# Respacing the late binarised-x groups (step, turn, copy, product, copy-out) across the units of block 0

A Trainium2 kernel in raw Bass, reviewed for correctness before it was run.

## The reference

~~~python
import numpy as np
import jax
import jax.numpy as jnp
def _softmax(x, axis=-1):
    return jax.nn.softmax(x, axis=axis)
def _gelu(x):
    return jax.nn.gelu(x, approximate=True)
def _silu(x):
    return jax.nn.silu(x)
def _sigmoid(x):
    return jax.nn.sigmoid(x)
def _layernorm(x, axis=-1, eps=1e-05):
    m = jnp.mean(x, axis=axis, keepdims=True)
    v = jnp.var(x, axis=axis, keepdims=True)
    return (x - m) / jnp.sqrt(v + eps)
def _scatter_add(tgt, idx, src, axis=0):
    return tgt.at[idx].add(src)
def _segment_sum(src, seg, n):
    return jax.ops.segment_sum(src, seg, n)
kernel_name = 'mk_adj_resnorm_d1_adj_r2_64b2d9'
def setup_inputs(seed: int=0):
    np.random.seed(seed)
    _w = jnp.asarray
    def _rec_inputs():
        import jax
        import jax.numpy as jnp
        _gk = jax.random.key(seed)
        x = -0.0002928 + 1 * jax.random.normal(jax.random.fold_in(_gk, 1), (8192, 256), jnp.float32)
        _a = jax.random.bernoulli(jax.random.fold_in(_gk, 2), 0.000244141, (8192, 8192))
        _a = jnp.logical_or(_a, jnp.eye(8192, dtype=bool))
        _af = _a.astype(jnp.float32)
        _af = _af * jax.random.uniform(jax.random.fold_in(_gk, 3), (8192, 8192), jnp.float32, 0.05, 1)
        adj = _af
        return (x, adj)
    x, adj = _rec_inputs()
    def _L0_gnn_setup():
        import jax, jax.numpy as jnp
        import numpy as np
        def _bin_sign(v):
            return jnp.sign(v)
        def _bin_sign_z(v):
            return jnp.maximum(jnp.sign(v), 0.0)
        key = jax.random.key(seed)
        k1, k2, k3 = jax.random.split(key, 3)
        N, D_IN, D_OUT = (4096, 256, 256)
        x = jax.random.normal(k1, (N, D_IN), dtype=jnp.float32)
        support = jax.random.uniform(k2, (N, N), dtype=jnp.float32)
        weight = jax.random.normal(k3, (D_OUT, D_IN), dtype=jnp.float32)
        return {'x': x, 'support': support, 'weight': weight}
    _L0_gnn_all = _L0_gnn_setup()
    _L0_gnn_in = {k: v for k, v in _L0_gnn_all.items() if k in ('weight',)}
    del _L0_gnn_all
    return {'x': x, 'adj': adj, 'L0_gnn_weight': _L0_gnn_in['weight']}
def reference(x, adj, L0_gnn_weight):
    import jax
    import jax.numpy as jnp
    def _L0_gnn_ref(x, support, weight):
        import jax, jax.numpy as jnp
        import numpy as np
        def _bin_sign(v):
            return jnp.sign(v)
        def _bin_sign_z(v):
            return jnp.maximum(jnp.sign(v), 0.0)
        bw = _bin_sign(weight)
        ba = _bin_sign_z(x)
        xw = ba @ bw.T
        out = support @ xw
        return jax.nn.relu(out)
    x = _layernorm(x + _L0_gnn_ref(x, adj, L0_gnn_weight), axis=-1)
    return x
_drawn_inputs = setup_inputs
def setup_inputs(seed=0):
    import zlib
    import numpy as np
    out = dict(_drawn_inputs(seed))
    spreads = {}
    factors = {}
    for name, (base, spread) in spreads.items():
        noise = np.random.default_rng([zlib.crc32(name.encode()), seed]).standard_normal(out[name].shape)
        drawn = base * np.exp(spread * noise) if base else spread * noise
        out[name] = jnp.asarray(drawn.astype(out[name].dtype))
    for name, factor in factors.items():
        out[name] = (out[name] * factor).astype(out[name].dtype)
    return out
~~~

## The kernel before

This version passed the check below.

~~~python
import concourse.bass as bass
from concourse import mybir
from contextlib import ExitStack
P = 128
Q = 32
G = P // Q
BANK = 512
def build(nc, x, adj, w, out):
    f32, f32r, bf16 = mybir.dt.float32, mybir.dt.float32r, mybir.dt.bfloat16
    ALU = mybir.AluOpType
    ACT = mybir.ActivationFunctionType
    N, D = x.shape
    MB = BANK
    NT = MB // Q
    MT = MB // P
    NBLK = N // MB
    PAIRS = NBLK // 2
    DH = D // P
    SLOTS = 4
    CH = 8
    KC = N // CH
    KG = KC // G
    KB = KG // Q
    UK = 2
    UE = UK * MB
    UPC = KB // UK
    UB = CH * UPC
    UP = 2 * UB
    RING = 6
    V_UNITS = 10
    TP = 4
    EPS = 1e-5
    UPP = 2
    PARTS = UB // UPP
    XPARTS = 8
    XK = CH * KB // XPARTS
    GK = 4
    GROUPS = CH * KB // GK
    UPG = GK // UK
    EARLY = 10
    TURNED = UPP
    STEP_BUFS = 2
    def late(g, delay):
        return 3 * (g - EARLY) + delay
    STEP, TURN, COPY, XW, XW_COPY = 0, 1, 3, 3, 7
    assert all(late(g, XW_COPY) < g * UPG for g in range(EARLY, GROUPS))
    PIECES = [(NBLK - 1, range(0, MT // 2)), (NBLK, range(MT // 2, MT))]
    kinds = ["V" if n % UB * V_UNITS % UB < V_UNITS else "P" for n in range(UP)]
    per_pair = {k: kinds.count(k) for k in "PV"}
    assert per_pair["P"] % TP == 0 and "VV" not in "".join(kinds + kinds[:1])
    def known_met(value):
        return isinstance(value, int) and value <= 0
    def in_pair(n):
        return kinds[:n].count(kinds[n])
    def ordinal(q, n):
        return q * per_pair[kinds[n]] + in_pair(n)
    def ring_slot(n):
        s = n % RING
        return s, n - RING if n >= RING else max(m for m in range(UP) if m % RING == s) - UP
    adj_v = adj.rearrange("(q h t i) (c g k) -> q h c g i t k", h=2, t=NT, i=Q, c=CH, g=G)
    x_turn = x.rearrange("(c g b j) d -> c g j b d", c=CH, g=G, b=KB)
    x_rows = x.rearrange("(q h m p) d -> q h p m d", h=2, m=MT, p=P)
    out_rows = out.rearrange("(q h m p) d -> q h p m d", h=2, m=MT, p=P)
    w_rows = w.rearrange("(a p) i -> p a i", p=P)
    ctx = ExitStack()
    with ctx:
        def sb(name, shape, dt):
            return ctx.enter_context(nc.sbuf_tensor(name, shape, dt))
        def sem(name):
            return ctx.enter_context(nc.semaphore(name))
        with nc.sbuf_tensor("x_sb", [P, CH * KB, D], f32) as x_sb:
            pass
        xw = sb("xw", [P, CH * KB, D], f32r)
        raw = sb("raw", [P, SLOTS, NT * KG], f32)
        turned = sb("turned", [P, TP, UE], f32)
        hi = sb("hi", [P, RING, UE], f32r)
        lo = sb("lo", [P, RING, UE], f32r)
        rows = sb("rows", [P, MT, D], f32)
        relu = sb("relu", [P, DH, MB], f32)
        ident = sb("ident", [P, P], f32)
        ident_b = sb("ident_b", [P, P], bf16)
        stats = sb("stats", [P, MT, 6], f32)
        mv = sb("mv", [P, MT, 2], f32)
        std = sb("std", [P, MT], f32)
        rstd = sb("rstd", [P, MT], f32)
        shift = sb("shift", [P, MT], f32)
        eps = sb("eps", [P, 1], f32)
        flat = [t.rearrange("p a b -> p (a b)") for t in (relu[:], rows[:])]
        step_x = flat[0].bitcast(bf16).rearrange("p (s k d) -> p s k d", s=STEP_BUFS, k=GK)
        step_xT = flat[1].bitcast(bf16).rearrange("p (s k a n) -> p s k a n", s=2, k=GK, a=DH)
        w_sb, w_neg = (flat[1][:, i * DH * D:(i + 1) * DH * D].rearrange("p (a i) -> p a i", a=DH) for i in range(2))
        sign_w = sb("sign_w", [P, DH, D], bf16)
        sign_wT = sb("sign_wT", [P, DH, D], bf16)
        ps = ctx.enter_context(nc.psum_tensor("ps", [P, 8 * BANK], f32))
        acc = [[ps[:, (2 * h + a) * BANK:(2 * h + a + 1) * BANK] for a in range(DH)] for h in range(2)]
        back = ps[:, 6 * BANK:8 * BANK].rearrange("p (m d) -> p m d", m=MT)
        turned_v = ps[:, 4 * BANK:6 * BANK]
        ps_xw = [ps[:, 2 * b * BANK:2 * (b + 1) * BANK].rearrange("p (k d) -> p k d", k=GK) for b in range(2)]
        xw_buf = [g % 2 if g < EARLY else 1 for g in range(GROUPS)]
        ps_xT = [ps[:, b * BANK:(b + 1) * BANK].bitcast(bf16).rearrange("p (k a n) -> p k a n", k=GK, a=DH)
                 for b in (6, 7)]
        ps_wT = ps[:, 4 * BANK:5 * BANK].bitcast(bf16)[:, 0:DH * D].rearrange("p (a d) -> p a d", a=DH)
        w_loaded = sem("w_loaded")
        x_loaded = [sem(f"x_loaded{i}") for i in range(XPARTS)]
        parts_loaded = [sem(f"parts_loaded{i}") for i in range(PARTS)]
        adj_loaded = [sem(f"adj_loaded{s}") for s in range(SLOTS)]
        rows_loaded = sem("rows_loaded")
        rows_stored = sem("rows_stored")
        zeroed = sem("zeroed")
        idents_made = sem("idents_made")
        w_negs = sem("w_negs")
        signs_made = sem("signs_made")
        signs_turned = sem("signs_turned")
        signs_copied = sem("signs_copied")
        steps_made = sem("steps_made")
        steps_turned = sem("steps_turned")
        steps_copied = sem("steps_copied")
        late_steps_copied = sem("late_steps_copied")
        xw_made = sem("xw_made")
        xw_copied = sem("xw_copied")
        units_turned = sem("units_turned")
        his_made = sem("his_made")
        p_los_made = sem("p_los_made")
        v_los_made = sem("v_los_made")
        units_used = sem("units_used")
        first_halves = sem("first_halves")
        relus_made = sem("relus_made")
        relus_turned = sem("relus_turned")
        sums_made = sem("sums_made")
        stats_made = sem("stats_made")
        mvs_made = sem("mvs_made")
        stds_made = sem("stds_made")
        rstds_made = sem("rstds_made")
        shifts_made = sem("shifts_made")
        blocks_done = sem("blocks_done")
        last_piece_done = sem("last_piece_done")
        block = ctx.enter_context(nc.Block())
        LOWER, UPPER = range(0, G // 2), range(G // 2, G)
        IN_TURNS = [g for both in zip(LOWER, UPPER) for g in both]
        def start_chunk(eng, q, h, c, quadrants):
            dst = raw[:, c % SLOTS, :].rearrange("p (t k) -> p t k", t=NT)
            for g in quadrants:
                eng.dma_start(dst[g * Q:(g + 1) * Q], adj_v[q, h, c, g]).then_inc(adj_loaded[c % SLOTS], 16)
        @block.sync
        def _(sp):
            sp.dma_start(w_sb, w_rows).then_inc(w_loaded, 16)
            def load_x(i):
                c, k = i * XK // KB, i * XK % KB
                for g in IN_TURNS:
                    sp.dma_start(x_sb[g * Q:(g + 1) * Q, i * XK:(i + 1) * XK],
                                 x_turn[c, g, :, k:k + XK]).then_inc(x_loaded[i], 16)
            def load_part(i):
                c, u = i * UPP // UPC, i * UPP % UPC
                k0, k1 = u * UK * Q, (u + UPP) * UK * Q
                dst = raw[:, c % SLOTS, :].rearrange("p (t k) -> p t k", t=NT)
                if c >= SLOTS:
                    sp.wait_ge(units_turned, (c - SLOTS) * UPC + u + UPP)
                for g in IN_TURNS:
                    sp.dma_start(dst[g * Q:(g + 1) * Q, :, k0:k1],
                                 adj_v[0, 0, c, g, :, :, k0:k1]).then_inc(parts_loaded[i], 16)
            def load_chunk(q, h, c):
                n = (q * 2 + h) * CH + c
                sp.wait_ge(units_turned, (n - SLOTS + 1) * UPC)
                start_chunk(sp, q, h, c, LOWER)
            def block_before(q, h):
                return (q, 0) if h else (q - 1, 1)
            def store_rows(q, h):
                sp.wait_ge(blocks_done, q * 2 + h + 1)
                sp.dma_start(out_rows[q, h], rows[:]).then_inc(rows_stored, 16)
            def load_rows(q, h):
                b = q * 2 + h
                if known_met(b):
                    sp.wait_ge(xw_made, GROUPS)
                else:
                    sp.wait_ge(rows_stored, b * 16)
                sp.dma_start(rows[:], x_rows[q, h]).then_inc(rows_loaded, 16)
            def load_block_0():
                early = EARLY * GK // XK
                for i in range(early - 1):
                    load_x(i)
                for i in range(PARTS):
                    for j in range(early, XPARTS):
                        if late(j * XK // GK, STEP) == i * UPP:
                            load_x(j)
                    load_part(i)
                    if i == 0:
                        load_x(early - 1)
            def load_block(q, h):
                for c in range(CH):
                    load_chunk(q, h, c)
                    if c == 2 and not known_met(q * 2 + h - 1):
                        store_rows(*block_before(*block_before(q, h)))
                    if c == 3:
                        load_rows(*block_before(q, h))
            load_block_0()
            load_block(0, 1)
            with sp.Fori(1, PAIRS) as q:
                for h in range(2):
                    load_block(q, h)
            store_rows(PAIRS - 1, 0)
            load_rows(PAIRS - 1, 1)
            for b, ms in PIECES:
                if b == NBLK - 1:
                    sp.wait_ge(blocks_done, NBLK)
                else:
                    sp.wait_ge(last_piece_done, 1)
                sp.dma_start(out_rows[PAIRS - 1, 1, :, ms[0]:ms[-1] + 1],
                             rows[:, ms[0]:ms[-1] + 1]).then_inc(rows_stored, 16)
            sp.wait_ge(rows_stored, (NBLK - 1 + len(PIECES)) * 16)
        @block.gpsimd
        def _(pool):
            pool.memset(ident[:], 0.0).then_inc(zeroed, 1)
            pool.memset(ident_b[:], 0.0).then_inc(zeroed, 1)
            pool.memset(eps[:], EPS).then_inc(idents_made, 1)
            pool.wait_ge(zeroed, 2)
            for m in (ident, ident_b):
                pool.affine_select(out=m[:], in_=m[:], compare_op=ALU.not_equal, fill=1.0, base=0,
                                   pattern=[[-1, P]], channel_multiplier=1).then_inc(idents_made, 1)
            def pair(q):
                for n in range(UP):
                    if kinds[n] != "P":
                        continue
                    t = in_pair(n) % TP
                    s, _ = ring_slot(n)
                    pool.wait_ge(his_made, q * UP + n + 1)
                    pool.tensor_tensor(lo[:, s], turned[:, t], hi[:, s].bitcast(f32),
                                       ALU.subtract).then_inc(p_los_made, 1)
            pair(0)
            with pool.Fori(1, PAIRS) as q:
                pair(q)
        @block.scalar
        def _(act):
            def copy_late_step(n):
                act.wait_ge(steps_turned, n + 1)
                act.wait_ge(xw_made, n - 1)
                act.activation(step_xT[:, n % 2], ps_xT[n % 2], ACT.Copy).then_inc(late_steps_copied, 1)
            def copy_xw(n):
                act.wait_ge(xw_made, n + 1)
                act.activation(xw[:, n * GK:(n + 1) * GK], ps_xw[xw_buf[n]], ACT.Copy).then_inc(xw_copied, 1)
            def make_hi(q, n):
                s, prev = ring_slot(n)
                act.wait_ge(units_turned, q * UP + n + 1)
                if not known_met(q * UP + prev + 1):
                    act.wait_ge(units_used, q * UP + prev + 1)
                t = in_pair(n)
                src = turned[:, t % TP] if kinds[n] == "P" else turned_v
                act.activation(hi[:, s], src, ACT.Copy).then_inc(his_made, 1)
            def make_relu(q, h):
                b = q * 2 + h
                act.wait_ge(first_halves, b + 1)
                if not known_met(b):
                    act.wait_ge(relus_turned, b * MT)
                for a in range(DH):
                    if a == 1:
                        act.wait_ge(units_used, (b + 1) * UB)
                    act.activation(relu[:, a], acc[h][a], ACT.Relu).then_inc(relus_made, 1)
            def make_std(b, ms):
                act.wait_ge(mvs_made, b + 1)
                act.activation(std[:, ms], mv[:, ms, 1], ACT.Sqrt, bias=eps[:]).then_inc(stds_made, 1)
            def normalise(b, m, last):
                act.wait_ge(shifts_made, b + 1)
                done = act.activation(rows[:, m], rows[:, m], ACT.Identity,
                                      bias=shift[:, m:m + 1], scale=rstd[:, m:m + 1])
                if last:
                    done.then_inc(blocks_done, 1)
            def ending(q, h, u):
                if u == RING - 1:
                    make_relu(q, h)
                if u == 18:
                    make_std(q * 2 + h, slice(0, MT))
                if 22 <= u < 22 + MT:
                    normalise(q * 2 + h, u - 22, u - 22 == MT - 1)
            def load_chunk_after(q, n):
                later, c = divmod(n // UPC + SLOTS, 2 * CH)
                in_block_0 = known_met(q) and n // UPC + SLOTS < CH
                beyond_the_end = isinstance(q, int) and q + later >= PAIRS
                if n % UPC == UPC - 1 and not in_block_0 and not beyond_the_end:
                    start_chunk(act, q + later, c // CH, c % CH, UPPER)
            def pair(q):
                for n in range(UP):
                    if not (known_met(q) and n < TURNED):
                        make_hi(q, n)
                        load_chunk_after(q, n)
                    for g in range(EARLY, GROUPS):
                        if known_met(q) and n == late(g, COPY):
                            copy_late_step(g)
                        if known_met(q) and n == late(g, XW_COPY):
                            copy_xw(g)
                    if n < UB and not known_met(q):
                        ending(q - 1, 1, n)
                    if n >= UB:
                        ending(q, 0, n - UB)
            act.wait_ge(idents_made, 3)
            for g in range(EARLY - XK // GK):
                copy_xw(g)
            for n in range(TURNED):
                make_hi(0, n)
            for g in range(EARLY - XK // GK, EARLY):
                copy_xw(g)
            pair(0)
            with act.Fori(1, PAIRS - 1) as q:
                pair(q)
            pair(PAIRS - 1)
            make_relu(PAIRS - 1, 1)
            for b, ms in PIECES:
                make_std(b, slice(ms[0], ms[-1] + 1))
            b, ms = PIECES[0]
            for m in ms:
                normalise(b, m, m == ms[-1])
        @block.vector
        def _(dve):
            dve.wait_ge(w_loaded, 16)
            dve.tensor_scalar(w_neg, w_sb, 0.0, None, ALU.is_lt).then_inc(w_negs, 1)
            dve.wait_ge(w_negs, 1)
            dve.scalar_tensor_tensor(out=sign_w[:], in0=w_sb, scalar=0.0, in1=w_neg,
                                     op0=ALU.is_gt, op1=ALU.subtract).then_inc(signs_made, 1)
            def make_step(n):
                dve.wait_ge(x_loaded[n * GK // XK], G * 16)
                if n >= STEP_BUFS:
                    dve.wait_ge(steps_turned, n - STEP_BUFS + 1)
                dve.tensor_scalar(step_x[:, n % STEP_BUFS], x_sb[:, n * GK:(n + 1) * GK], 0.0, None,
                                  ALU.is_gt).then_inc(steps_made, 1)
            def copy_step(n):
                dve.wait_ge(steps_turned, n + 1)
                if n >= 2:
                    dve.wait_ge(xw_made, n - 1)
                dve.tensor_copy(step_xT[:, n % 2], ps_xT[n % 2]).then_inc(steps_copied, 1)
            dve.wait_ge(signs_turned, 1)
            dve.tensor_copy(sign_wT[:], ps_wT).then_inc(signs_copied, 1)
            def turn(q, n):
                h, c, u = n // UB, n % UB // UPC, n % UPC
                s = c % SLOTS
                if known_met(q) and n < UB:
                    if n % UPP == 0:
                        dve.wait_ge(parts_loaded[n // UPP], G * 16)
                elif u == 0:
                    dve.wait_ge(adj_loaded[s], ((q * 2 + h - 1) * (CH // SLOTS) + c // SLOTS + 1) * G * 16)
                t = in_pair(n)
                if known_met(q) and n == 0:
                    dve.wait_ge(signs_copied, 1)
                if kinds[n] == "P":
                    dst = turned[:, t % TP]
                    if not known_met(ordinal(q, n) - TP + 1):
                        dve.wait_ge(p_los_made, ordinal(q, n) - TP + 1)
                else:
                    dst = turned_v
                    if not known_met(ordinal(q, n)):
                        dve.wait_ge(v_los_made, ordinal(q, n))
                src = raw[:, c % SLOTS, :].rearrange("p (t k j) -> p k t j", t=NT, j=Q)[:, u * UK:(u + 1) * UK]
                dve.transpose(dst.rearrange("p (k t j) -> p k t j", k=UK, j=Q), src).then_inc(units_turned, 1)
            def make_lo(q, n):
                s, _ = ring_slot(n)
                dve.wait_ge(his_made, q * UP + n + 1)
                dve.tensor_tensor(lo[:, s], turned_v[:, :],
                                  hi[:, s].bitcast(f32), ALU.subtract).then_inc(v_los_made, 1)
            def add_rows(ms):
                dve.tensor_tensor(rows[:, ms], back[:, ms], rows[:, ms], ALU.add).then_inc(sums_made, 1)
            def make_stats(b, m):
                dve.wait_ge(sums_made, b + 1)
                dve.bn_stats(stats[:, m], rows[:, m]).then_inc(stats_made, 1)
            def make_mv(m):
                return dve.bn_aggr(mv[:, m], stats[:, m])
            def make_rstd(b, ms):
                dve.wait_ge(stds_made, b + 1)
                dve.reciprocal(rstd[:, ms], std[:, ms]).then_inc(rstds_made, 1)
            def make_shift(b, ms):
                dve.wait_ge(rstds_made, b + 1)
                dve.scalar_tensor_tensor(out=shift[:, ms], in0=mv[:, ms, 0], scalar=-1.0, in1=rstd[:, ms],
                                         op0=ALU.mult, op1=ALU.mult).then_inc(shifts_made, 1)
            def ending(q, h, u):
                b, whole = q * 2 + h, slice(0, MT)
                if u == 13:
                    dve.wait_ge(relus_turned, (b + 1) * MT)
                    dve.wait_ge(rows_loaded, (b + 1) * 16)
                    add_rows(whole)
                if u == 14:
                    for m in range(MT):
                        make_stats(b, m)
                if u == 15:
                    dve.wait_ge(stats_made, (b + 1) * MT)
                if u == 16:
                    for m in range(MT):
                        last = make_mv(m)
                    last.then_inc(mvs_made, 1)
                if u == 20:
                    make_rstd(b, whole)
                if u == 21:
                    make_shift(b, whole)
            def pair(q):
                for n in range(UP):
                    for g in range(EARLY, GROUPS):
                        if known_met(q) and n == late(g, STEP):
                            make_step(g)
                    if not (known_met(q) and n < TURNED):
                        turn(q, n)
                    if n and kinds[n - 1] == "V" and not (known_met(q) and n < TURNED):
                        make_lo(q, n - 1)
                    if n < UB and not known_met(q):
                        ending(q - 1, 1, n)
                    if n >= UB:
                        ending(q, 0, n - UB)
            make_step(0)
            for g in range(1, EARLY):
                if g == EARLY - XK // GK:
                    copy_step(g - 1)
                    for n in range(TURNED):
                        turn(0, n)
                    for n in range(TURNED - 1):
                        if kinds[n] == "V":
                            make_lo(0, n)
                make_step(g)
                if g != EARLY - XK // GK:
                    copy_step(g - 1)
            copy_step(EARLY - 1)
            assert kinds[-1] == "P"
            pair(0)
            with dve.Fori(1, PAIRS) as q:
                pair(q)
            dve.wait_ge(rows_loaded, NBLK * 16)
            for b, ms in PIECES:
                dve.wait_ge(relus_turned, (NBLK - 1) * MT + ms[-1] + 1)
                add_rows(slice(ms[0], ms[-1] + 1))
                for m in ms:
                    make_stats(b, m)
                dve.wait_ge(stats_made, (NBLK - 1) * MT + ms[-1] + 1)
                for m in ms:
                    last = make_mv(m)
                last.then_inc(mvs_made, 1)
            b, ms = PIECES[0]
            make_rstd(b, slice(ms[0], ms[-1] + 1))
            make_shift(b, slice(ms[0], ms[-1] + 1))
            b, ms = PIECES[1]
            make_rstd(b, slice(ms[0], ms[-1] + 1))
            dve.wait_ge(rstds_made, b + 1)
            for m in ms:
                last = dve.tensor_scalar(rows[:, m], rows[:, m], mv[:, m, 0:1], rstd[:, m:m + 1],
                                         ALU.subtract, ALU.mult)
            last.then_inc(last_piece_done, 1)
        @block.tensor
        def _(pe):
            pe.wait_ge(idents_made, 3)
            pe.wait_ge(signs_made, 1)
            for a in range(DH):
                for i in range(DH):
                    last = pe.transpose(ps_wT[:, i, a * P:(a + 1) * P], sign_w[:, a, i * P:(i + 1) * P], ident_b[:])
            last.then_inc(signs_turned, 1)
            def wait_step_copied(n):
                if n < EARLY:
                    pe.wait_ge(steps_copied, n + 1)
                else:
                    pe.wait_ge(late_steps_copied, n + 1 - EARLY)
            def turn_step(n):
                pe.wait_ge(steps_made, n + 1)
                if n >= 2:
                    wait_step_copied(n - 2)
                for k in range(GK):
                    for i in range(DH):
                        last = pe.transpose(ps_xT[n % 2][:, k, i], step_x[:, n % STEP_BUFS, k, i * P:(i + 1) * P],
                                            ident_b[:])
                last.then_inc(steps_turned, 1)
            def make_xw(n):
                wait_step_copied(n)
                if n >= 2:
                    pe.wait_ge(xw_copied, max(m for m in range(n) if xw_buf[m] == xw_buf[n]) + 1)
                for k in range(GK):
                    for i in range(DH):
                        last = pe.matmul(ps_xw[xw_buf[n]][:, k], step_xT[:, n % 2, k, i], sign_wT[:, i],
                                         start=(i == 0), stop=(i == DH - 1))
                last.then_inc(xw_made, 1)
            turn_step(0)
            pe.wait_ge(signs_copied, 1)
            for g in range(1, EARLY):
                if g == EARLY - XK // GK:
                    make_xw(g - 1)
                turn_step(g)
                if g != EARLY - XK // GK:
                    make_xw(g - 1)
            make_xw(EARLY - 1)
            def use_unit(q, n):
                h, u = n // UB, n % UB
                s, _ = ring_slot(n)
                if known_met(q) and n == 0:
                    pe.wait_ge(xw_copied, EARLY)
                if known_met(q) and n < UB and n % UPG == 0 and n // UPG >= EARLY:
                    pe.wait_ge(xw_copied, n // UPG + 1)
                if u == 0 and not known_met(q):
                    pe.wait_ge(relus_made, ((q - 1) * 2 + h + 1) * DH)
                pe.wait_ge(p_los_made if kinds[n] == "P" else v_los_made, ordinal(q, n) + 1)
                def product(k, a, part):
                    step = u * UK + k
                    return pe.matmul(acc[h][a], xw[:, step, a * P:(a + 1) * P], part[:, s, k * MB:(k + 1) * MB],
                                     start=(step == 0 and part is hi), stop=(step == CH * KB - 1 and part is lo))
                if u == UB - 1:
                    for a in range(DH):
                        for k in range(UK):
                            for part in (hi, lo):
                                last = product(k, a, part)
                        if a == 0:
                            last.then_inc(first_halves, 1)
                else:
                    for k in range(UK):
                        for a in range(DH):
                            for part in (hi, lo):
                                last = product(k, a, part)
                last.then_inc(units_used, 1)
            def turn_back(q, h):
                if not known_met(q * 2 + h):
                    pe.wait_ge(sums_made, q * 2 + h)
                for a in range(DH):
                    pe.wait_ge(relus_made, (q * 2 + h) * DH + a + 1)
                    for m in range(MT):
                        last = pe.transpose(back[:, m, a * P:(a + 1) * P], relu[:, a, m * P:(m + 1) * P],
                                            ident[:])
                        if a == DH - 1:
                            last.then_inc(relus_turned, 1)
            BACK_AT = 4
            def pair(q):
                for n in range(UP):
                    for g in range(EARLY, GROUPS):
                        if known_met(q) and n == late(g, TURN):
                            turn_step(g)
                        if known_met(q) and n == late(g, XW):
                            make_xw(g)
                    use_unit(q, n)
                    if n == BACK_AT and not known_met(q):
                        turn_back(q - 1, 1)
                    if n == UB + BACK_AT:
                        turn_back(q, 0)
            pair(0)
            with pe.Fori(1, PAIRS) as q:
                pair(q)
            turn_back(PAIRS - 1, 1)
_INS = ['x', 'adj', 'L0_gnn_weight']
_OUTS = [((8192, 256), 'float32')]
def kernel(**inputs):
    import numpy as _np
    import concourse.bacc as _bacc
    from concourse import mybir as _mybir
    from concourse.bass_utils import run_bass_kernel_spmd as _run
    nc = _bacc.Bacc("TRN2", target_bir_lowering=False, num_devices=1)
    arrays, args = {}, []
    for name in _INS:
        a = _np.ascontiguousarray(inputs[name])
        arrays[f"in_{name}_dram"] = a
        args.append(nc.dram_tensor(f"in_{name}_dram", a.shape, _mybir.dt.from_np(a.dtype), kind="ExternalInput").ap())
    for i, (shape, dtype) in enumerate(_OUTS):
        dt = _mybir.dt.from_np(_np.dtype(dtype))
        args.append(nc.dram_tensor(f"out_{i}_dram", shape, dt, kind="ExternalOutput").ap())
    build(nc, *args)
    r = _run(nc, [arrays], core_ids=[0])
    got = tuple(r.results[0][f"out_{i}_dram"] for i in range(len(_OUTS)))
    return got[0]
~~~

## The change

The ten early groups of (x > 0) @ sign(w).T are made before the main loop, and the last six are interleaved with the first units of block 0. The change spaces those six groups four units apart instead of three. It also moves each stage's delay except `TURN`, so the step falls in the same unit as its transpose and the copy of the transposed step comes three units later. This should spread the extra Vector, Scalar and Tensor work more evenly while every group still lands in `xw` before its first use, which the assert on `late(g, XW_COPY) < g * UPG` checks.

~~~diff
--- before.py
+++ after.py
@@ -40,10 +40,10 @@
     EARLY = 10
     TURNED = UPP
     STEP_BUFS = 2
     def late(g, delay):
-        return 3 * (g - EARLY) + delay
-    STEP, TURN, COPY, XW, XW_COPY = 0, 1, 3, 3, 7
+        return 4 * (g - EARLY) + delay
+    STEP, TURN, COPY, XW, XW_COPY = 1, 1, 4, 4, 8
     assert all(late(g, XW_COPY) < g * UPG for g in range(EARLY, GROUPS))
     PIECES = [(NBLK - 1, range(0, MT // 2)), (NBLK, range(MT // 2, MT))]
     kinds = ["V" if n % UB * V_UNITS % UB < V_UNITS else "P" for n in range(UP)]
     per_pair = {k: kinds.count(k) for k in "PV"}
~~~

## The check

The check is the build for the chip, then a run in the instruction-level simulator with its race detector on. The run must end, and the outputs must be finite and agree with the reference within bounds. The ways it can end:

A. it passes
B. a data race: two accesses to the same memory (SBUF, PSUM or DRAM) that nothing orders, a PSUM bank conflict among them
C. a semaphore race: a wait that different increments can meet, or an increment or clear that is not ordered with a wait and can change what the wait sees
D. deadlock or hang: instructions wait on each other for ever, whether the build finds the cycle, the simulator stops, or the run times out
E. NaN or inf turns up in an output or on the way
F. wrong values: finite, but they differ from the reference by more than the check allows
G. a read of memory that was never written or still holds another tile's data, or an access out of bounds
H. the build refuses the kernel: no space, an operand or instruction that the hardware rules do not allow, or a check of the builder such as low-precision accumulation
I. the chip stops the program with an error

## The review, before the run

Constants: UB=32, UP=64, UPP=2, UPG=2, GK=4, XK=8, XPARTS=8, PARTS=16, GROUPS=16, EARLY=10.

**New schedule, g = 10..15.**
- STEP and TURN fall at units 1, 5, 9, 13, 17, 21.
- COPY and XW fall at 4, 8, …, 24.
- XW_COPY falls at 8, 12, …, 28.
- The assert holds; the tightest case is g=15, with 28 < 30.

**Other users of `late`.** Vector, Scalar and Tensor test `n == late(...)` with n stepping by one, so any integer is reached. The Sync queue tests it differently, in `load_block_0`:

`if late(j * XK // GK, STEP) == i * UPP: load_x(j)`

Here `i * UPP` takes only the even values 0, 2, …, 30.
- Before the change, j = 5, 6, 7 (g = 10, 12, 14) gave 0, 6, 12, which matched i = 0, 3, 6.
- Now they give 4·0+1 = 1, 4·2+1 = 9 and 4·4+1 = 17. All are odd, so none ever matches.

The first loop issues `load_x(0..3)` and the `i == 0` branch issues `load_x(4)`. Nothing else calls `load_x`, so x parts 5, 6 and 7 are never loaded. `x_loaded[5..7]` have no increment anywhere.

**Consequence.** Vector at n=1 runs `make_step(10)`, which waits `dve.wait_ge(x_loaded[n * GK // XK], G * 16)`. That is `x_loaded[5] >= 64`, and the semaphore stays at 0. The other queues then stop:
- **Vector** has turned units 0 and 1 only, so `units_turned` stays at 2 and `steps_made` at 10.
- **Tensor** uses unit 0. At n=1 `turn_step(10)` comes before `use_unit` and waits `steps_made >= 11`.
- **Scalar** stops in `make_hi(0, 2)` on `units_turned >= 3`.
- **GpSimd** makes the lo of unit 1 (kind P), then waits for `his_made >= 3` for unit 2, also P.
- **Sync** passes part 8, which needs `units_turned >= 2`, and stops at part 9, which needs 4.

No queue can release another. The Trainium skill's page on debugging hangs lists an unsatisfiable semaphore wait as a basic cause of a kernel-level hang. The wait stands before the read, so the unloaded part of `x_sb` is never read and no NaN or stale value appears first.

**Checked and found safe, apart from that:**
- Early groups: groups 0..9 need `x_loaded[0..4]`. Each gets 4 DMAs × 16 = 64, and their code is untouched.
- `step_x` reuse: `make_step(n)` waits `steps_turned >= n - 1`. With STEP and TURN in one unit, Tensor simply waits on `steps_made`, so there is no race and no cycle.
- `step_xT` reuse: `copy_late_step(n)` waits `xw_made >= n - 1`, so the buffer's previous group has been multiplied.
- `ps_xT` reuse: `turn_step(n)` waits for the copy of group n-2.
- `ps_xw[1]` reuse: `make_xw(g)` waits `xw_copied >= g`. At unit 8 Scalar's ascending loop runs `copy_xw(10)` before `copy_late_step(11)`. `copy_xw(10)` needs the product Tensor issues at unit 4, so there is no cycle.
- Banks 2–3: the last late copy is at unit 28, and `acc[1]` starts at unit 32. Tensor waits `xw_copied >= 16` at unit 30.
- `xw` over `x_sb`: the storage is shared, but group g is overwritten only after its step, transpose and product.
- `rows` over `step_xT`: the first `load_rows` waits `xw_made >= GROUPS`. `relu` over `step_x` is first written in unit 37, long after the last step.
- Shapes, dtypes, SBUF space and numerics are unchanged.

The place that deserves least trust is the equality in `load_block_0`, which silently requires even STEP times. The assert does not cover it.

Chances: A 1%, B 1%, C 0.5%, D 95.5%, E 0.5%, F 0.5%, G 0.5%, H 0.4%, I 0.1%.

Forecast: D.

## The result

The version deadlocked.

~~~text
DeadlockException: Deadlock detected!
simulate(): machine quiescent with 20 timeline(s) still parked — deadlock:
  core 0 I-111: parked on SemWait { wait: SyncWait { sync_type: semaphore, id: 143, ant_name: Some("units_turned"), wait_mode: sem_ge_imm, wait_value: Some(4), wait_reg: None }, receive_overhead_ns: 0 }
  core 0 I-1910: parked on SemWait { wait: SyncWait { sync_type: semaphore, id: 106, ant_name: Some("x_loaded5"), wait_mode: sem_ge_imm, wait_value: Some(64), wait_reg: None }, receive_overhead_ns: 11 }
  core 0 I-2822: parked on SemWait { wait: SyncWait { sync_type: semaphore, id: 137, ant_name: Some("steps_made"), wait_mode: sem_ge_imm, wait_value: Some(11), wait_reg: None }, receive_overhead_ns: 12 }
  core 0 I-478: parked on SemWait { wait: SyncWait { sync_type: semaphore, id: 144, ant_name: Some("his_made"), wait_mode: sem_ge_imm, wait_value: Some(3), wait_reg: None }, receive_overhead_ns: 35 }
  core 0 I-480: parked on DeviceAcquire { device: Engine { engine: Pool, component: WAIT_STAGE }, role: OTHER, parts: DeviceParts { mask: 65535, mode: 0 } }
  core 0 I-482: parked on DeviceAcquire { device: Engine { engine: Pool, component: WAIT_STAGE }, role: OTHER, parts: DeviceParts { mask: 65535, mode: 0 } }
  core 0 I-484: parked on DeviceAcquire { device: Engine { engine: Pool, component: WAIT_STAGE }, role: OTHER, parts: DeviceParts { mask: 65535, mode: 0 } }
  core 0 I-486: parked on DeviceAcquire { device: Engine { engine: Pool, component: WAIT_STAGE }, role: OTHER, parts: DeviceParts { mask: 65535, mode: 0 } }
  core 0 I-488: parked on DeviceAcquire { device: Engine { engine: Pool, component: WAIT_STAGE }, role: OTHER, parts: DeviceParts { mask: 65535, mode: 0 } }
  core 0 I-490: parked on DeviceAcquire { device: Engine { engine: Pool, component: WAIT_STAGE }, role: OTHER, parts: DeviceParts { mask: 65535, mode: 0 } }
  core 0 I-492: parked on DeviceAcquire { device: Engine { engine: Pool, component: WAIT_STAGE }, role: OTHER, parts: DeviceParts { mask: 65535, mode: 0 } }
  core 0 I-494: parked on DeviceAcquire { device: Engine { engine: Pool, component: WAIT_STAGE }, role: OTHER, parts: DeviceParts { mask: 65535, mode: 0 } }
  core 0 I-502: parked on DeviceAcquire { device: Engine { engine: Pool, component: ISSUE_QUEUE }, role: OTHER, parts: DeviceParts { mask: 65535, mode: 0 } }
  core 0 I-776: parked on SemWait { wait: SyncWait { sync_type: semaphore, id: 143, ant_name: Some("units_turned"), wait_mode: sem_ge_imm, wait_value: Some(3), wait_reg: None }, receive_overhe
~~~

## The repair

A later version passed the same check. Against the failing version:

~~~diff
--- before.py
+++ after.py
@@ -37,12 +37,12 @@
     GK = 4
     GROUPS = CH * KB // GK
     UPG = GK // UK
-    EARLY = 10
+    EARLY = 8
     TURNED = UPP
     STEP_BUFS = 2
     def late(g, delay):
-        return 4 * (g - EARLY) + delay
-    STEP, TURN, COPY, XW, XW_COPY = 1, 1, 4, 4, 8
+        return 3 * (g - EARLY) + delay
+    STEP, TURN, COPY, XW, XW_COPY = 0, 1, 3, 2, 6
     assert all(late(g, XW_COPY) < g * UPG for g in range(EARLY, GROUPS))
     PIECES = [(NBLK - 1, range(0, MT // 2)), (NBLK, range(MT // 2, MT))]
     kinds = ["V" if n % UB * V_UNITS % UB < V_UNITS else "P" for n in range(UP)]
~~~

## Which parts matter

Each of these was run through the same check:

- only the part of the repair at lines 40 to 40 (from `EARLY = 10`) of the failing version: was refused by the build ("AssertionError:  /   line 549, in kernel: build(nc, *args) /   line 46, in build: assert all(late(g, XW_COPY) < g * UPG for g in range(EARLY, GROUPS))")
- only the part of the repair at lines 44 to 45 (from `return 4 * (g - EARLY) + delay`) of the failing version: passed the check

## Why

**The fault.** The change moves `STEP` from 0 to 1 and the spacing from 3 to 4. `late(g, STEP)` is used by the Vector queue to place `make_step(g)`, and also by the Sync queue to place the load that feeds it:

`if late(j * XK // GK, STEP) == i * UPP:`

With `UPP` = 2, `XK` = 8 and `GK` = 4, the right side takes only the values 0, 2, …, 30. For `j` = 5, 6, 7 the groups are 10, 12, 14. In the version before, the left side was 0, 6, 12, so the match came at `i` = 0, 3, 6. After the change it is 4·0+1, 4·2+1, 4·4+1, that is 1, 9, 17. All are odd, so no `i` matches and `load_x(5)`, `load_x(6)` and `load_x(7)` are never emitted.

The other calls give `load_x(0)` to `load_x(3)` in the first loop and `load_x(4)` at `i == 0`. Nothing else increments `x_loaded`.

**How the message arises.** In code order, the waiter is Vector in `pair(0)` at n = 1, where `make_step(10)` comes before anything else of that unit. It waits on `x_loaded[10 * 4 // 8]` for `G * 16`: `x_loaded5`, value 64. There is no holder: the Sync code that should come earlier is absent from the program. The other queues follow:

- Tensor at n = 1 calls `turn_step(10)`, which waits for `steps_made` 11; ten steps were made.
- Units 0 and 1 were turned before `pair(0)`, so `units_turned` is 2. Scalar in `make_hi(0, 2)` waits for 3.
- Sync in `load_part(9)` (chunk 4, u = 2) waits for `units_turned` 4. Part 8 needed only 2.
- GpSimd has done unit 1 and waits for `his_made` 3 for unit 2.

These are the five semaphore waits printed. The `DeviceAcquire` lines for Pool are consistent with work queued behind its wait.

**The repair.** The runs of parts decide. Lines 44 to 45 alone passed. They restore spacing 3 and `STEP` = 0, so with `EARLY` = 10 the issue times are again 0, 6, 12 and the three loads exist. This cures the fault, because the missing increments are emitted again.

Line 40 alone (`EARLY = 8`) was refused by the assert: with spacing 4 and delay 8, g = 12 gives 24 < 24, which is false. It has nothing to do with the cure. With the whole repair, `early` becomes 4 and parts 4 to 7 are due at 0, 6, 12, 18, all even.

Within lines 44 to 45, `TURN` is unchanged, and only the spacing and `STEP` enter the Sync test. `COPY`, `XW` and `XW_COPY` do not. The version before passed with `XW` 3 and `XW_COPY` 7, so the new values 2 and 6 are not needed for the cure. By arithmetic, spacing 4 with `STEP` = 0 gives 0, 8, 16 and would emit the loads; not run. Spacing 3 with `STEP` = 1 gives 1, 7, 13 and would lose them; not run.

The equality test itself remains. Another odd `STEP` would drop loads again, and no assert covers it.

**Not settled.** The tool text is cut off within the line of `I-776`, so 14 of the 20 parked timelines are shown, and what is shown gives no current semaphore values. Whether a spacing of 4 would pass once the loads are emitted is not shown.

## On a chip

It would hang on the chip too, because by the code no instruction ever raises `x_loaded5`, so Vector's wait cannot be met on any machine. The Trainium skill's page on debugging hangs names unsatisfiable semaphore waits as a cause of kernel hangs, and says an execute that outlives the limit is reported as `NRT_TIMEOUT` or status 1204. No chip run is shown.

## The review in hindsight

The review was right in both letter and cause. The deciding step was to look for every use of `late`, not just the three engine loops that test `n == late(...)`. It noted that the Sync queue compares against `i * UPP`, which takes only even values, and put the new numbers in: "Now they give 4·0+1 = 1, 4·2+1 = 9 and 4·4+1 = 17."

It then counted the increments of `x_loaded[5..7]` as none and followed each queue to its stop. The waits it predicted, `x_loaded[5] >= 64`, `steps_made >= 11`, `units_turned >= 3`, `his_made >= 3` and Sync's part 9 at 4, are the five the tool printed. It also noted that the assert does not cover the equality in `load_block_0`.

No flaw in the reasoning shows against the result.

## What to carry to other kernels

When a schedule constant changes, find every place that evaluates it, including queues that emit code only if an equality holds. If one side of that equality steps by more than one, put the new values in and check that each lands on the grid, since a miss drops the instruction at build time without a word. Then count the emitted increments of each semaphore against its waits. An assert on one end of a schedule, here the last copy, says nothing about whether the first load is issued.
